# A change to a kernel

A Trainium2 kernel in Tile for eight cores. Each change is traced through the code before it is run; then its result is given, and at the end why.

## The inputs

From the reference program:

~~~python
kernel_name = 'mk_adaln_d1_jaxref_r8_cdbb3a'
~~~

The reference program's inputs, by name, type and shape, before any split over the cores:

~~~text
L0_attn_x: bfloat16 [4, 512, 256]
L0_attn_wq: bfloat16 [256, 256]
L0_attn_bq: bfloat16 [256]
L0_attn_wk: bfloat16 [256, 256]
L0_attn_bk: bfloat16 [256]
L0_attn_wv: bfloat16 [256, 256]
L0_attn_bv: bfloat16 [256]
L0_attn_wg: bfloat16 [256, 256]
L0_attn_bg: bfloat16 [256]
L0_attn_wo: bfloat16 [256, 256]
L0_attn_bo: bfloat16 [256]
L0_attn_gn_w: bfloat16 [256]
L0_attn_gn_b: bfloat16 [256]
L0_attn_gamma: bfloat16 [16]
L0_ffn_gate_kernel: bfloat16 [256, 8]
L0_ffn_w0_kernel: bfloat16 [8, 256, 512]
L0_ffn_w1_kernel: bfloat16 [8, 256, 512]
L0_ffn_wo_kernel: bfloat16 [8, 512, 256]
L0_c: bfloat16 [4, 256]
L0_wmod: bfloat16 [256, 1536]
~~~

## The kernel

This version passes the check below. Parts that the changes do not touch are left out, as marked.

~~~python
import concourse.bass as bass
import concourse.tile as tile
from concourse import mybir
from concourse.libnrt import (
    PhysicalAddress,
    get_dma_mask_from_physical,
    logical_to_physical_core_id,
)
F32 = mybir.dt.float32
BF = mybir.dt.bfloat16
I32 = mybir.dt.int32
U32 = mybir.dt.uint32
ALU = mybir.AluOpType
ACT = mybir.ActivationFunctionType
ENG = mybir.EngineType
EPS = 1e-5
C = 96
FB = 4
def input_shard_spec():
    b = ("core_a", "core_b")
    spec = {"L0_attn_x": (b, None, None), "L0_c": (b, None)}
    for n in ("wq", "wk", "wv", "wg"):
        spec["L0_attn_" + n] = (None, "hbm")
    for n in ("bq", "bk", "bv", "bg", "gn_w", "gn_b", "gamma"):
        spec["L0_attn_" + n] = ("hbm",)
    return spec
def kernel(tc, ins, outs):
    nc = tc.nc
    A = {k.replace("L0_", "").replace("attn_", "").replace("ffn_", "f_"): v[:] for k, v in ins.items()}
    out = outs[0][:]
    pid = nc.partition_id()
    hh = pid % 2
    with (
        tc.sbuf_pool(name="cst", bufs=1) as cst,
        tc.sbuf_pool(name="wts", bufs=1) as wts,
        tc.sbuf_pool(name="act", bufs=1) as act,
        tc.sbuf_pool(name="rot", bufs=2) as rot,
    ):
        def wview(n):
# ... lines 40 to 46 stand in the diff
            wmv = A["wmod"].rearrange("(k p) n -> p k n", p=128)
            nc.scalar.dma_start(wmod[:, :, 0:512], wmv[:, :, 0:512])
            xb = act.tile([128, 4, 256], BF, name="xb")
# ... lines 50 to 66 stand in the diff
            nc.sync.dma_start(wo[:, 1, :], A["wo"][bass.ds(128 - hh * 128, 128), :])
            xo = act.tile([128, 2, 256], BF, name="xo")
            nc.sync.dma_start(xo[:], A["x"][0, bass.ds(hh * 256, 256), :].rearrange("(t p) d -> p t d", p=128))
            w0 = wts.tile([128, 8, 2, 512], BF, name="w0")
            w1 = wts.tile([128, 8, 2, 512], BF, name="w1")
            w2 = wts.tile([128, 8, 4, 256], BF, name="w2")
            bob = cst.tile([128, 256], BF, name="bob")
            gk = wts.tile([128, 2, 8], BF, name="gk")
            nc.vector.memset(bob[:].bitcast(U32), 0)
            nc.sync.dma_start(bob[0:1, :], A["bo"].rearrange("(o n) -> o n", o=1))
            nc.sync.dma_start(gk[:], A["f_gate_kernel"].rearrange("(k p) n -> p k n", p=128))
            for e in range(8):
                nc.sync.dma_start(w0[:, e], A["f_w0_kernel"][e].rearrange("(k p) n -> p k n", p=128))
                nc.sync.dma_start(w1[:, e], A["f_w1_kernel"][e].rearrange("(k p) n -> p k n", p=128))
                nc.sync.dma_start(w2[:, e], A["f_wo_kernel"][e].rearrange("(k p) n -> p k n", p=128))
            idr = cst.tile([128, 8, 128], BF, name="idr")
# ... lines 83 to 112 stand in the diff
            G = act.tile([128, 512], BF, name="G")
# ... lines 114 to 130 stand in the diff
            xn = act.tile([128, 4, 256], BF, name="xn")
            for t in range(4):
                nc.vector.bn_stats(st[:, t, :], xb[:, t, :])
                nc.vector.bn_aggr(mv[:, t, :], st[:, t, :])
                if t % 2:
# ... lines 136 to 150 stand in the diff
                nc.gpsimd.affine_select(out=tv, in_=tv, pattern=[[16, 8], [0, 16]], compare_op=ALU.is_ge,
                                        fill=0.0, base=15, channel_multiplier=-1)
            def vdiag(c):
                return vb[:, c, 0:8 * 144].rearrange("p (h x) -> p h x", x=144)[:, :, 0:16]
# ... lines 155 to 169 stand in the diff
            gsg = act.tile([128, 512], F32, name="gsg")
            wos = wts.tile([128, 2, 256], BF, name="wos")
            bog = act.tile([128, 256], BF, name="bog")
# ... lines 173 to 184 stand in the diff
                        for k in range(2):
                            nc.tensor.matmul(pm[:, j:j + 1], wmod[:, k, off:off + 128], sc[:, k:k + 1],
# ... lines 187 to 206 stand in the diff
                        nc.tensor.matmul(pk[:], wkv[:, k, 0:128], hT[:, k, hs_[h]], start=(k == 0), stop=(k == 1))
                    nc.vector.tensor_scalar(kT[:, hs_[h]], pk[:], colf[:, 1:2], None, ALU.add)
                def projq(h):
                    pq = pp.tile([128, 256], F32, name="pq%d" % h, tag="pp")
                    for k in range(2):
# ... lines 212 to 224 stand in the diff
                                                dk8.unsqueeze(2).to_broadcast([128, 8, 16]), ALU.mult)
                def projg(h):
# ... lines 227 to 233 stand in the diff
                    if c == 0:
                        nc.vector.tensor_tensor(sb_[:, 0, :], pu[:], bd[:], ALU.mult)
                    else:
                        um = rot.tile([128, 128], F32, name="um")
                        nc.vector.tensor_tensor(um[:], pu[:], bd[:], ALU.mult)
# ... lines 239 to 253 stand in the diff
                        nc.tensor.matmul(pr[:, cs], sb_[:, c - 1, :], qd[:, cs], start=True, stop=False)
# ... lines 255 to 330 stand in the diff
                    pa = PhysicalAddress.from_phys(pp_, node_id=arm.node_id_4)
                    mask = get_dma_mask_from_physical(arm.pa.phys, pp_)
# ... lines 333 to 338 stand in the diff
                rs3 = act.tile([128, 2], F32, name="rs3")
                xn2 = act.tile([128, 2, 256], BF, name="xn2")
                for t in range(2):
                    nc.tensor.matmul(pas[t][:], ones[:], bog[:], start=True, stop=False)
                    nc.tensor.matmul(pas[t][:], ident[:], xo[:, t, :], start=False, stop=False)
                    nc.tensor.matmul(pas[t][:], G[:, bass.ds(hh * 256 + t * 128, 128)], wos[:, 0, :], start=False, stop=False)
                for t in range(2):
                    nc.tensor.matmul(pas[t][:], Gr[:, t * 128:(t + 1) * 128], wos[:, 1, :], start=False, stop=True)
                    nc.vector.bn_stats(st3[:, t, :], pas[t][:])
                    nc.vector.bn_aggr(mv3[:, t, :], st3[:, t, :])
                    nc.vector.tensor_scalar(rs3[:, t:t + 1], mv3[:, t, 1:2], EPS, None, ALU.add)
                    nc.gpsimd.tensor_tensor(rs3[:, t:t + 1], rs3[:, t:t + 1], mhalf[:, 0:1], ALU.pow)
                    nc.scalar.activation(x1[:, t, :], pas[t][:], ACT.Copy)
                for t in range(2):
                    nc.vector.tensor_scalar(xn2[:, t, :], pas[t][:], mv3[:, t, 0:1], rs3[:, t:t + 1], ALU.subtract, ALU.mult)
            with (
                tc.psum_pool(name="pq", bufs=2) as pq,
                tc.manual_schedule(),
            ):
                h2T = act.tile([128, 2, 256], BF, name="h2T")
                pt2 = [pq.tile([128, 2, 128], BF, name="pt2%d" % t, tag="y") for t in range(2)]
                pl = pq.tile([128, 2, 8], F32, name="pl", tag="a")
                for t in range(2):
                    for k in range(2):
                        nc.tensor.transpose(pt2[t][:, k, :], xn2[:, t, k * 128:(k + 1) * 128], ident[:])
                for t in range(2):
                    cs = slice(t * 128, (t + 1) * 128)
                    for k in range(2):
                        if t == 0:
                            nc.scalar.activation(h2T[:, k, cs], pt2[t][:, k, :], ACT.Identity, bias=modc[:, 4 + k:5 + k], scale=modc[:, 6 + k:7 + k])
                        else:
                            nc.vector.tensor_scalar(h2T[:, k, cs], pt2[t][:, k, :], modc[:, 6 + k:7 + k], modc[:, 4 + k:5 + k], ALU.mult, ALU.add)
                    for k in range(2):
                        nc.tensor.matmul(pl[:, t, :], h2T[:, k, cs], gk[:, k, :], start=(k == 0), stop=(k == 1))
                m8 = act.tile([128, 2, 8], F32, name="m8")
                i8 = act.tile([128, 2, 8], U32, name="i8")
                for t in range(2):
                    nc.vector.max(m8[:, t, :], pl[:, t, :])
                for t in range(2):
                    nc.vector.max_index(i8[:, t, :], m8[:, t, :], pl[:, t, :])
                eq = act.tile([128, 2, 2, 8], F32, name="eq")
                for t in range(2):
                    nc.vector.tensor_tensor(eq[:, t], it8[:].unsqueeze(1).to_broadcast([128, 2, 8]),
                                            i8[:, t, 0:2].unsqueeze(2).to_broadcast([128, 2, 8]), ALU.is_equal)
                sel = act.tile([128, 2, 8], BF, name="sel")
                nc.vector.tensor_tensor(sel[:], eq[:, :, 0, :], eq[:, :, 1, :], ALU.add)
                psr = pq.tile([128, 2, 8], F32, name="psr", tag="b")
                nc.tensor.matmul(psr[:, 0, :], tri[:], sel[:, 0, :], start=True, stop=True)
                nc.tensor.matmul(psr[:, 1, :], ones[:], sel[:, 0, :], start=True, stop=False)
                nc.tensor.matmul(psr[:, 1, :], tri[:], sel[:, 1, :], start=False, stop=True)
                dm = act.tile([128, 2], F32, name="dm")
                nc.vector.tensor_tensor(dm[:], m8[:, :, 0], m8[:, :, 1], ALU.subtract)
                th = act.tile([128, 2], F32, name="th")
                nc.scalar.activation(th[:], dm[:], ACT.Tanh, scale=0.5)
                slot = act.tile([128, 2, 8], BF, name="slot")
                nc.vector.tensor_tensor(slot[:], psr[:], sel[:], ALU.mult)
                P = act.tile([128, 2, 8, C], BF, name="P")
                Pw = act.tile([128, 2, 8, C], BF, name="Pw")
                comb = act.tile([128, 2, 8], F32, name="comb")
                w12 = act.tile([128, 2, 2], F32, name="w12")
                def pbuild(a, b):
                    for t in range(2):
                        nc.vector.tensor_tensor(P[:, t, a:b, :], itc[:].unsqueeze(1).to_broadcast([128, b - a, C]),
                                                slot[:, t, a:b].unsqueeze(2).to_broadcast([128, b - a, C]), ALU.is_equal)
                def weights():
                    nc.vector.tensor_scalar(w12[:, :, 0], th[:], 0.5, 0.5, ALU.mult, ALU.add)
                    nc.vector.tensor_scalar(w12[:, :, 1], th[:], -0.5, 0.5, ALU.mult, ALU.add)
                    nc.vector.tensor_tensor(eq[:].rearrange("p t j e -> p (t j) e"), eq[:].rearrange("p t j e -> p (t j) e"),
                                            w12[:].rearrange("p t j -> p (t j)").unsqueeze(2).to_broadcast([128, 4, 8]), ALU.mult)
                    nc.vector.tensor_tensor(comb[:], eq[:, :, 0, :], eq[:, :, 1, :], ALU.add)
                def pwbuild(g):
                    for t in range(2):
                        nc.gpsimd.tensor_tensor(Pw[:, t, 4 * g:4 * g + 4, :], P[:, t, 4 * g:4 * g + 4, :],
                                                comb[:, t, 4 * g:4 * g + 4].unsqueeze(2).to_broadcast([128, 4, C]), ALU.mult)
                xgT = act.tile([128, 2, 8, C], BF, name="xgT")
                PT = act.tile([C, 8, 256], BF, name="PT")
                po = [pq.tile([128, 256], F32, name="po%d" % t, tag="o") for t in range(2)]
                inters = {}
                ys = {}
                def gath(a, b):
                    es = slice(a, b)
                    for k, tag in ((0, "a"), (1, "b")):
                        pg_ = pq.tile([128, b - a, C], F32, name="pg%d%d" % (a, k), tag=tag)
                        for t in range(2):
                            nc.tensor.matmul(pg_[:], xn2[:, t, k * 128:(k + 1) * 128], P[:, t, es, :], start=(t == 0), stop=(t == 1))
                        if k == 0:
                            nc.scalar.activation(xgT[:, k, es, :], pg_[:], ACT.Identity, bias=modc[:, 4 + k:5 + k], scale=modc[:, 6 + k:7 + k])
                        else:
                            nc.vector.tensor_scalar(xgT[:, k, es, :], pg_[:], modc[:, 6 + k:7 + k], modc[:, 4 + k:5 + k], ALU.mult, ALU.add)
                def ptr(g):
                    ptt = pq.tile([C, 4, 256], BF, name="ptt%d" % g, tag="y")
                    for j in range(4):
                        for t in range(2):
                            nc.tensor.transpose(ptt[:, j, t * 128:(t + 1) * 128], Pw[:, t, 4 * g + j, :], ident[:])
                    nc.scalar.activation(PT[:, 4 * g:4 * g + 4, :], ptt[:], ACT.Copy)
                def ffn(e):
                    p0 = pq.tile([128, 4, C], F32, name="p0%d" % e, tag="a")
                    p1 = pq.tile([128, 4, C], F32, name="p1%d" % e, tag="b")
# ... lines 437 to 440 left out
                    s0 = rot.tile([128, 4, C], BF, name="s0%d" % e, tag="s0")
                    nc.scalar.activation(s0[:], p0[:], ACT.Silu)
                    inters[e] = rot.tile([128, 4, C], BF, name="in%d" % e, tag="inter")
                    nc.vector.tensor_tensor(inters[e][:], p1[:], s0[:], ALU.mult)
                def yout(e):
                    py = pq.tile([C, 256], F32, name="py%d" % e, tag="y")
                    for m in range(4):
                        nc.tensor.matmul(py[:], inters[e][:, m, :], w2[:, e, m, :], start=(m == 0), stop=(m == 3))
                    ys[e] = rot.tile([C, 256], BF, name="ys%d" % e, tag="ys")
                    nc.vector.tensor_tensor(ys[e][:], py[:], gab[0:C, 256:512], ALU.mult)
# ... lines 451 to 457 left out
                def overflow():
                    nv = nc.values_load(cnt[127:128, 0:1], min_val=0, max_val=256)
                    with tc.If(nv > C, preferred_fallthrough_block=False):
                        cov = act.tile([128, 2, 8], F32, name="cov")
                        nc.vector.tensor_scalar(cov[:], slot[:], float(C) + 0.5, None, ALU.is_ge)
                        nc.vector.tensor_tensor(cov[:], cov[:], comb[:], ALU.mult)
                        with tc.For_i(0, 8) as e:
                            inter = rot.tile([128, 4, 256], BF, name="fint", tag="fint")
                            for m in range(4):
                                p0 = pq.tile([128, 256], F32, name="fp0%d" % m, tag="a")
                                p1 = pq.tile([128, 256], F32, name="fp1%d" % m, tag="b")
                                for w, p in ((w0, p0), (w1, p1)):
                                    for k in range(2):
                                        nc.tensor.matmul(p[:], w[:, bass.ds(e, 1), k, m * 128:(m + 1) * 128].rearrange("p o n -> p (o n)"), h2T[:, k, :],
                                                         start=(k == 0), stop=(k == 1))
                                s0 = rot.tile([128, 256], BF, name="fs0%d" % m, tag="fs0")
                                nc.scalar.activation(s0[:], p0[:], ACT.Silu)
                                nc.vector.tensor_tensor(inter[:, m, :], p1[:], s0[:], ALU.mult)
                            for t in range(2):
                                py = pq.tile([128, 256], F32, name="fpy%d" % t, tag="y")
                                for m in range(4):
                                    nc.tensor.matmul(py[:], inter[:, m, t * 128:(t + 1) * 128], w2[:, bass.ds(e, 1), m, :].rearrange("p o n -> p (o n)"),
                                                     start=(m == 0), stop=(m == 3))
                                yg = rot.tile([128, 256], F32, name="fyg%d" % t, tag="fyg")
                                nc.vector.tensor_tensor(yg[:], py[:], gab[:, 256:512], ALU.mult)
                                nc.vector.scalar_tensor_tensor(x1[:, t, :], yg[:], cov[:, t, bass.ds(e, 1)], x1[:, t, :], ALU.mult, ALU.add)
# ... lines 484 to 510 left out
                for t in range(2):
                    nc.vector.tensor_tensor(ob[:, t * 256:(t + 1) * 256], po[t][:], x1[:, t, :], ALU.add)
# ... lines 513 to 528 left out
~~~

## The check

Each version is built for the chip and then run in the instruction-level simulator with its race detector on. The run must end, and the outputs must be finite and agree with the reference within bounds. A version can fail by a data race, a semaphore race, a deadlock, NaN or inf, wrong values, a read of memory that it has not written, or a refusal by the build. The simulator fills memory that was never written with NaN and refuses most reads of bytes that still belong to an earlier tile. Tile gives a tile its slot at its first write; tiles of one tag take their slots in the order in which the code first writes them, while other ready work may be reordered; a deadlock over slots is found when the kernel is built.

## Change 1, to the kernel above

~~~diff
--- before.py
+++ after.py
@@ -40,7 +40,6 @@
             return A[n].rearrange("(k p) n -> p k n", p=128)
         with tc.manual_schedule():
             growb = cst.tile([128, 8], BF, name="growb")
-            nc.scalar.dma_start(growb[:], A["gamma"].partition_broadcast(128))
             cT = cst.tile([128, 2], BF, name="cT")
             nc.scalar.dma_start(cT[:], A["c"].rearrange("o (k p) -> p (o k)", p=128), allow_slow_non_contiguous=True)
             wmod = wts.tile([128, 2, 1536], BF, name="wmod")
@@ -50,17 +49,20 @@
             xv = A["x"][0].rearrange("(t p) d -> p t d", p=128)
             for h in range(2):
                 nc.sync.dma_start(xb[:, 2 * h:2 * h + 2, :], xv[:, 2 * h:2 * h + 2, :])
+            nc.sync.dma_start(growb[:], A["gamma"].partition_broadcast(128))
             wqT = wts.tile([128, 2, 128], BF, name="wqT")
             wkv = wts.tile([128, 2, 256], BF, name="wkv")
             wgT = wts.tile([128, 2, 128], BF, name="wgT")
             nc.sync.dma_start(wkv[:, :, 0:128], wview("wk"))
             nc.sync.dma_start(wqT[:], wview("wq"))
             nc.sync.dma_start(wkv[:, :, 128:256], wview("wv"))
-            nc.sync.dma_start(wgT[:], wview("wg"))
             brow = cst.tile([128, 256], BF, name="brow")
+            ones = cst.tile([128, 128], BF, name="ones")
+            nc.vector.memset(ones[:], 1.0)
             nc.vector.memset(brow[:].bitcast(U32), 0)
             nc.sync.dma_start(brow[0:1, 0:128], A["bk"].rearrange("(o n) -> o n", o=1))
             nc.sync.dma_start(brow[0:1, 128:256], A["bv"].rearrange("(o n) -> o n", o=1))
+            nc.sync.dma_start(wgT[:], wview("wg"))
             nc.sync.dma_start(wmod[:, :, 512:1536], wmv[:, :, 512:1536])
             wo = wts.tile([128, 2, 256], BF, name="wo")
             nc.sync.dma_start(wo[:, 0, :], A["wo"][bass.ds(hh * 128, 128), :])
@@ -83,30 +85,28 @@
             nc.vector.memset(idr[:].rearrange("p h n -> p (h n)").bitcast(U32), 0x3F803F80)
             ident = cst.tile([128, 128], BF, name="ident")
             nc.vector.memset(ident[:], 1.0)
-            ones = cst.tile([128, 128], BF, name="ones")
-            nc.vector.memset(ones[:], 1.0)
+            cols = cst.tile([128, 6], BF, name="cols")
+            colf = cst.tile([128, 6], F32, name="colf")
+            gsrc = A["gamma"]
+            def colload(i, n):
+                nc.gpsimd.dma_start(cols[:, i:i + 1], A[n].rearrange("(p o) -> p o", o=1), allow_slow_non_contiguous=True)
+            colload(0, "bq")
+            colload(1, "bk")
+            nc.gpsimd.dma_start(cols[:, 2:3], bass.AP(gsrc.tensor, gsrc.offset, [[1, 8], [0, 16], [1, 1]]),
+                                allow_slow_non_contiguous=True)
+            nc.gpsimd.affine_select(out=ident[:], in_=ident[:], pattern=[[1, 128]], compare_op=ALU.is_equal,
+                                    fill=0.0, base=0, channel_multiplier=-1)
             nc.gpsimd.affine_select(out=idr[:], in_=idr[:], pattern=[[0, 8], [1, 128]], compare_op=ALU.is_equal,
-                                    fill=0.0, base=0, channel_multiplier=-1)
-            nc.gpsimd.affine_select(out=ident[:], in_=ident[:], pattern=[[1, 128]], compare_op=ALU.is_equal,
                                     fill=0.0, base=0, channel_multiplier=-1)
             ipar = cst.tile([128, 2], I32, name="ipar")
             nc.gpsimd.iota(ipar[:], pattern=[[0, 2]], base=0, channel_multiplier=1)
-            cols = cst.tile([128, 6], BF, name="cols")
-            gsrc = A["gamma"]
-            for i, n in enumerate(("bq", "bk", "bg", "gn_w", "gn_b")):
-                nc.gpsimd.dma_start(cols[:, i:i + 1], A[n].rearrange("(p o) -> p o", o=1), allow_slow_non_contiguous=True)
-                if i == 1:
-                    nc.gpsimd.dma_start(cols[:, 5:6], bass.AP(gsrc.tensor, gsrc.offset, [[1, 8], [0, 16], [1, 1]]),
-                                        allow_slow_non_contiguous=True)
             mhalf = cst.tile([128, 2], F32, name="mhalf")
             nc.vector.memset(mhalf[:], -0.5)
-            tri = cst.tile([128, 128], BF, name="tri")
-            itc = cst.tile([128, C], BF, name="itc")
-            it8 = cst.tile([128, 8], U32, name="it8")
-            nc.gpsimd.iota(it8[:], pattern=[[1, 8]], base=0, channel_multiplier=0, allow_small_or_imprecise_dtypes=True)
-            bd = cst.tile([128, 128], BF, name="bd")
-            bda = cst.tile([128, 128], F32, name="bda")
             zr = cst.tile([128, 128], F32, name="zr")
+            nc.vector.memset(zr[:], 0.0)
+            epsr = cst.tile([128, 4], F32, name="epsr")
+            nc.vector.memset(epsr[:], 0.0)
+            nc.vector.memset(epsr[:, 1:2], EPS)
             vb = act.tile([128, 4, 8 * 128 + 128], BF, name="vb")
             nc.vector.memset(vb[:, 0, :].bitcast(U32), 0)
             Gr = act.tile([128, 256], BF, name="Gr")
@@ -114,17 +114,16 @@
             ob = act.tile([128, 512], BF, name="ob")
             F = act.tile([128, 8, 512], BF, name="F")
             x1 = act.tile([128, 2, 256], F32, name="x1")
-            mpar = cst.tile([128, 2], F32, name="mpar")
             D = cst.tile([128, 8, 128], BF, name="D")
             gsc = cst.tile([128, 8, 128], BF, name="gsc")
             sc = cst.tile([128, 2], BF, name="sc")
             nc.scalar.activation(sc[:], cT[:], ACT.Silu)
+            for g in range(2):
+                nc.scalar.activation(gsc[:, 4 * g:4 * g + 4, :], growb[:, 4 * g:4 * g + 4].unsqueeze(2).to_broadcast([128, 4, 128]), ACT.Copy)
             def dscan(hs):
                 nc.vector.memset(gsc[:, hs, 0:1], 0.0)
                 nc.vector.tensor_tensor_scan(D[:, hs].rearrange("p h n -> p (h n)"), gsc[:, hs].rearrange("p h n -> p (h n)"),
                                              idr[:, hs].rearrange("p h n -> p (h n)"), 0.0, ALU.mult, ALU.add)
-            for g in range(2):
-                nc.scalar.activation(gsc[:, 4 * g:4 * g + 4, :], growb[:, 4 * g:4 * g + 4].unsqueeze(2).to_broadcast([128, 4, 128]), ACT.Copy)
             st = act.tile([128, 4, 6], F32, name="st")
             mv = act.tile([128, 4, 2], F32, name="mv")
             rs = act.tile([128, 4], F32, name="rs")
@@ -136,15 +135,24 @@
                     ts = slice(t - 1, t + 1)
                     nc.vector.tensor_scalar(rs[:, ts], mv[:, ts, 1], EPS, None, ALU.add)
                     nc.gpsimd.tensor_tensor(rs[:, ts], rs[:, ts], mhalf[:], ALU.pow)
+            colload(3, "bg")
+            colload(4, "gn_w")
+            colload(5, "gn_b")
+            nc.gpsimd.memset(vb[:, 1, :].bitcast(U32), 0)
             nc.gpsimd.memset(F[:].rearrange("p r n -> p (r n)").bitcast(U32), 0)
-            nc.gpsimd.memset(tri[:], 1.0)
-            nc.gpsimd.memset(zr[:], 0.0)
-            nc.gpsimd.affine_select(out=tri[:], in_=tri[:], pattern=[[1, 128]], compare_op=ALU.is_ge,
-                                    fill=0.0, base=0, channel_multiplier=-1)
-            nc.gpsimd.iota(itc[:], pattern=[[1, C]], base=1, channel_multiplier=0, allow_small_or_imprecise_dtypes=True)
+            mpar = cst.tile([128, 2], F32, name="mpar")
+            nc.vector.tensor_scalar(ipar[:], ipar[:], 4, 1, ALU.logical_shift_right, ALU.bitwise_and)
+            nc.vector.tensor_copy(mpar[:, 1:2], ipar[:, 0:1])
+            nc.vector.tensor_scalar(mpar[:, 0:1], mpar[:, 1:2], -1.0, 1.0, ALU.mult, ALU.add)
+            bd = cst.tile([128, 128], BF, name="bd")
+            bda = cst.tile([128, 128], F32, name="bda")
+            tri = cst.tile([128, 128], BF, name="tri")
+            itc = cst.tile([128, C], BF, name="itc")
+            it8 = cst.tile([128, 8], U32, name="it8")
             scb = cst.tile([128, 2, 128], BF, name="scb")
             modc = cst.tile([128, 8], F32, name="modc")
-            def sel(t):
+            def sel(t, v):
+                nc.gpsimd.memset(t[:], v)
                 tv = t[:].rearrange("p (a b) -> p a b", b=16)
                 nc.gpsimd.affine_select(out=tv, in_=tv, pattern=[[-16, 8], [0, 16]], compare_op=ALU.is_ge,
                                         fill=0.0, base=0, channel_multiplier=1)
@@ -155,15 +163,13 @@
             dk8 = D[:, :, 127]
             Dq = cst.tile([128, 128], F32, name="Dq")
             g128 = Dq[:, 127:128]
-            colf = cst.tile([128, 6], F32, name="colf")
             bqe = cst.tile([128, 2], F32, name="bqe")
             hT = act.tile([128, 2, 512], BF, name="hT")
             qeo = act.tile([128, 2, 512], BF, name="qeo")
-            qT = act.tile([128, 512], BF, name="qT")
             qd = act.tile([128, 512], BF, name="qd")
             kT = act.tile([128, 512], BF, name="kT")
             gT = act.tile([128, 512], BF, name="gT")
-            kd = act.tile([128, 4, 128], BF, name="kd")
+            kd = act.tile([128, 3, 128], BF, name="kd")
             sb_ = act.tile([128, 3, 128], BF, name="sb_")
             st2 = act.tile([128, 4, 6], F32, name="st2")
             gab = act.tile([128, 512], F32, name="gab")
@@ -173,12 +179,18 @@
         with tc.collective(replica_groups=[list(range(8))], shared_outs=[Gr[:], F[:]], sems=3) as cc:
             with (
                 tc.psum_pool(name="ps1", bufs=1) as ps1,
+                tc.psum_pool(name="ps2", bufs=2) as ps2,
                 tc.psum_pool(name="pp", bufs=3) as pp,
                 tc.manual_schedule(),
             ):
-                psc = ps1.tile([128, 4, 512], F32, name="psc")
+                pr = ps1.tile([128, 512], F32, name="pr")
                 am = [rot.tile([128, 8, 128], BF, name="am%d" % c, tag="am") for c in range(4)]
-                s3 = [rot.tile([128, 256], BF, name="s3%d" % c, tag="s3") for c in range(4)]
+                s3 = [rot.tile([128, 512], BF, name="s3%d" % c, tag="s3") for c in range(3)]
+                hs_ = [slice(0, 256), slice(256, 512)]
+                def warm(n):
+                    for i in range(n):
+                        nc.tensor.matmul(pr[:, 0:256].rearrange("p (a n) -> p a n", a=2), ones[:],
+                                         ones[:].unsqueeze(1).to_broadcast([128, 2, 128]), start=True, stop=True)
                 def modcols(j0, offs):
                     pm = pp.tile([128, 4], F32, name="pm%d" % j0, tag="pp")
                     for j, off in enumerate(offs):
@@ -187,20 +199,16 @@
                                              start=(k == 0), stop=(k == 1))
                     nc.vector.tensor_copy(modc[:, j0:j0 + 2], pm[:, 0:2])
                     nc.vector.tensor_scalar_add(modc[:, j0 + 2:j0 + 4], pm[:, 2:4], 1.0)
-                for i in range(9):
-                    nc.tensor.matmul(psc[:, i % 4, 0:256].rearrange("p (a n) -> p a n", a=2), ones[:],
-                                     ones[:].unsqueeze(1).to_broadcast([128, 2, 128]), start=True, stop=True)
-                hs_ = [slice(0, 256), slice(256, 512)]
                 def norm(h):
                     for u in (2 * h, 2 * h + 1):
                         nc.vector.tensor_scalar(xn[:, u, :], xb[:, u, :], mv[:, u, 0:1], rs[:, u:u + 1], ALU.subtract, ALU.mult)
                 def transp(h):
                     pt = pp.tile([128, 2, 256], BF, name="pt%d" % h, tag="pp")
-                    for t in range(2):
-                        for k in range(2):
+                    for k in range(2):
+                        for t in range(2):
                             nc.tensor.transpose(pt[:, k, t * 128:(t + 1) * 128], xn[:, 2 * h + t, k * 128:(k + 1) * 128], ident[:])
-                    nc.scalar.activation(hT[:, 0, hs_[h]], pt[:, 0, :], ACT.Identity, bias=modc[:, 0:1], scale=modc[:, 2:3])
-                    nc.scalar.activation(hT[:, 1, hs_[h]], pt[:, 1, :], ACT.Identity, bias=modc[:, 1:2], scale=modc[:, 3:4])
+                    for k in range(2):
+                        nc.scalar.activation(hT[:, k, hs_[h]], pt[:, k, :], ACT.Identity, bias=modc[:, k:k + 1], scale=modc[:, 2 + k:3 + k])
                 def projk(h):
                     pk = pp.tile([128, 256], F32, name="pk%d" % h, tag="pp")
                     for k in range(2):
@@ -212,13 +220,18 @@
                         nc.tensor.matmul(pq[:], wqT[:, k, :], hT[:, k, hs_[h]], start=(k == 0), stop=(k == 1))
                     for par in range(2):
                         nc.scalar.activation(qeo[:, par, hs_[h]], pq[:], ACT.Identity, bias=bqe[:, par:par + 1], scale=mpar[:, par:par + 1])
-                    nc.vector.scalar_tensor_tensor(qd[:, hs_[h]].rearrange("p (c n) -> p c n", n=128), pq[:].rearrange("p (c n) -> p c n", n=128),
-                                                   colf[:, 0:1], Dq[:].unsqueeze(1).to_broadcast([128, 2, 128]), ALU.add, ALU.mult)
+                    return pq
+                def qdec(h, pq):
+                    n0 = 1 - h
+                    nc.vector.scalar_tensor_tensor(qd[:, h * 256 + n0 * 128:h * 256 + 256].rearrange("p (c n) -> p c n", n=128),
+                                                   pq[:, n0 * 128:256].rearrange("p (c n) -> p c n", n=128),
+                                                   colf[:, 0:1], Dq[:].unsqueeze(1).to_broadcast([128, 2 - n0, 128]), ALU.add, ALU.mult)
                 def projkv(c):
                     pkv = pp.tile([128, 256], F32, name="pkv%d" % c, tag="pp")
-                    for k in range(2):
-                        nc.tensor.matmul(pkv[:], hT[:, k, c * 128:(c + 1) * 128], wkv[:, k, :], start=(k == 0), stop=False)
-                    nc.tensor.matmul(pkv[:], ones[:], brow[:], start=False, stop=True)
+                    o = 0 if c < 3 else 128
+                    for k in range(2):
+                        nc.tensor.matmul(pkv[:, o:256], hT[:, k, c * 128:(c + 1) * 128], wkv[:, k, o:256], start=(k == 0), stop=False)
+                    nc.tensor.matmul(pkv[:, o:256], ones[:], brow[:, o:256], start=False, stop=True)
                     nc.scalar.activation(vdiag(c), pkv[:, 128:256].rearrange("p (h x) -> p h x", x=16), ACT.Copy)
                     if c < 3:
                         nc.vector.tensor_tensor(kd[:, c, :].rearrange("p (h x) -> p h x", x=16), pkv[:, 0:128].rearrange("p (h x) -> p h x", x=16),
@@ -227,7 +240,7 @@
                     pg = pp.tile([128, 256], F32, name="pg%d" % h, tag="pp")
                     for k in range(2):
                         nc.tensor.matmul(pg[:], wgT[:, k, :], hT[:, k, hs_[h]], start=(k == 0), stop=(k == 1))
-                    nc.scalar.activation(gT[:, hs_[h]], pg[:], ACT.Silu, bias=colf[:, 2:3])
+                    nc.scalar.activation(gT[:, hs_[h]], pg[:], ACT.Silu, bias=colf[:, 3:4])
                 def state(c):
                     pu = pp.tile([128, 128], F32, name="pu%d" % c, tag="pp")
                     nc.tensor.matmul(pu[:], kd[:, c, :], vdiag(c), start=True, stop=True)
@@ -239,15 +252,18 @@
                         nc.vector.scalar_tensor_tensor(sb_[:, c, :], sb_[:, c - 1, :], g128, um[:], ALU.mult, ALU.add)
                 def scores(c):
                     cs = slice(c * 128, (c + 1) * 128)
-                    o = (c % 2) * 256
-                    for i in range(4):
+                    pA = ps2.tile([128, 4, 128], F32, name="psA%d" % c, tag="sA")
+                    pB = ps2.tile([128, 4, 128], F32, name="psB%d" % c, tag="sB")
+                    for i in (0, 2, 1, 3):
                         r = slice(32 * i, 32 * i + 32)
-                        nc.tensor.matmul(psc[:, i, o:o + 256].rearrange("p (a n) -> p a n", a=2), kT[r, cs], qeo[r, :, cs], start=True, stop=True,
+                        nc.tensor.matmul((pA, pB)[i // 2][:, 2 * (i % 2):2 * (i % 2) + 2, :], kT[r, cs], qeo[r, :, cs], start=True, stop=True,
                                          tile_position=(32 * i, 0))
-                    nc.scalar.activation(s3[c][:], psc[:, 3, o:o + 256], ACT.Copy)
-                    nc.vector.tensor_tensor(am[c][:, 0:6, :].rearrange("p (i a) n -> p i (a n)", a=2), psc[:, 0:3, o:o + 256],
-                                            D[:, 0:6, :].rearrange("p (i a) n -> p i (a n)", a=2), ALU.mult)
-                    nc.gpsimd.tensor_tensor(am[c][:, 6:8, :].rearrange("p a n -> p (a n)"), s3[c][:], D[:, 6:8, :].rearrange("p a n -> p (a n)"), ALU.mult)
+                    nc.vector.tensor_tensor(am[c][:, 0:4, :], pA[:], D[:, 0:4, :], ALU.mult)
+                    if c == 3:
+                        nc.vector.tensor_tensor(am[c][:, 4:8, :], pB[:], D[:, 4:8, :], ALU.mult)
+                    else:
+                        nc.scalar.activation(s3[c][:], pB[:].rearrange("p a n -> p (a n)"), ACT.Copy)
+                        nc.gpsimd.tensor_tensor(am[c][:, 4:8, :].rearrange("p a n -> p (a n)"), s3[c][:], D[:, 4:8, :].rearrange("p a n -> p (a n)"), ALU.mult)
                 def retn(c):
                     cs = slice(c * 128, (c + 1) * 128)
                     if c:
@@ -255,76 +271,78 @@
                     for h in range(8):
                         nc.tensor.matmul(pr[:, cs], vb[:, c, h * 128:(h + 1) * 128], am[c][:, h, :], start=(c == 0 and h == 0), stop=(h == 7))
                     nc.vector.bn_stats(st2[:, c, :], pr[:, cs])
-                pr = ps1.tile([128, 512], F32, name="pr")
+                def modrow(g):
+                    gs = slice(g * 256, g * 256 + 256)
+                    off = (512, 1280)[g]
+                    pgm = pp.tile([128, 256], F32, name="pgm%d" % g, tag="pp")
+                    for k in range(2):
+                        nc.tensor.matmul(pgm[:], scb[:, k, :], wmod[:, k, off:off + 256], start=(k == 0), stop=(k == 1))
+                    nc.scalar.activation(gab[:, gs], pgm[:], ACT.Abs, scale=2.0)
+                    nc.vector.tensor_scalar(gsg[:, gs], pgm[:], 0.0, 0.5, ALU.is_ge, ALU.subtract)
+                    nc.vector.scalar_tensor_tensor(gab[:, gs], gab[:, gs], 0.5, gsg[:, gs], ALU.max, ALU.mult)
+                warm(14)
+                modcols(0, (0, 128, 256, 384))
                 norm(0)
-                modcols(0, (0, 128, 256, 384))
                 transp(0)
                 dscan(slice(0, 4))
                 norm(1)
-                nc.vector.tensor_scalar(ipar[:], ipar[:], 4, 1, ALU.logical_shift_right, ALU.bitwise_and)
-                nc.vector.tensor_copy(mpar[:, 1:2], ipar[:, 0:1])
-                nc.vector.tensor_scalar(mpar[:, 0:1], mpar[:, 1:2], -1.0, 1.0, ALU.mult, ALU.add)
-                nc.vector.tensor_copy(colf[:], cols[:])
+                nc.vector.tensor_copy(colf[:, 0:3], cols[:, 0:3])
                 nc.vector.tensor_scalar(bqe[:], mpar[:], colf[:, 0:1], None, ALU.mult)
+                warm(5)
+                projk(0)
+                pq0 = projq(0)
+                nc.vector.tensor_tensor_scan(Dq[:], colf[:, 2:3].to_broadcast([128, 128]), zr[:], 1.0, ALU.mult, ALU.add)
+                transp(1)
+                qdec(0, pq0)
                 dscan(slice(4, 8))
-                projk(0)
-                nc.vector.tensor_tensor_scan(Dq[:], colf[:, 5:6].to_broadcast([128, 128]), zr[:], 1.0, ALU.mult, ALU.add)
-                projq(0)
-                transp(1)
                 scores(0)
+                nc.vector.tensor_copy(scb[:], sc[:].unsqueeze(2).to_broadcast([128, 2, 128]))
+                projk(1)
+                pq1 = projq(1)
                 projkv(0)
-                nc.vector.memset(vb[:, 1, :].bitcast(U32), 0)
-                nc.gpsimd.memset(bd[:], 1.0)
-                sel(bd)
+                nc.vector.tensor_copy(colf[:, 3:6], cols[:, 3:6])
+                sel(bd, 1.0)
+                qdec(1, pq1)
+                scores(1)
                 projkv(1)
-                projk(1)
-                projq(1)
-                scores(1)
+                nc.gpsimd.memset(vb[:, 2:4, :].rearrange("p c n -> p (c n)").bitcast(U32), 0)
                 state(0)
-                nc.gpsimd.memset(vb[:, 2:4, :].rearrange("p c n -> p (c n)").bitcast(U32), 0)
                 retn(0)
                 projkv(2)
+                scores(2)
                 projkv(3)
-                scores(2)
                 state(1)
                 retn(1)
+                sel(bda, 1.0 / 16.0)
+                modrow(0)
+                scores(3)
                 projg(0)
-                scores(3)
-                nc.vector.tensor_copy(scb[:], sc[:].unsqueeze(2).to_broadcast([128, 2, 128]))
-                pgm = pp.tile([128, 512], F32, name="pgm", tag="pp")
-                for g, off in enumerate((512, 1280)):
-                    for k in range(2):
-                        nc.tensor.matmul(pgm[:, g * 256:(g + 1) * 256], scb[:, k, :], wmod[:, k, off:off + 256], start=(k == 0), stop=(k == 1))
-                nc.scalar.activation(gab[:], pgm[:], ACT.Abs, scale=2.0)
-                nc.vector.tensor_scalar(gsg[:], pgm[:], 0.0, 0.5, ALU.is_ge, ALU.subtract)
-                nc.vector.scalar_tensor_tensor(gab[:], gab[:], 0.5, gsg[:], ALU.max, ALU.mult)
                 state(2)
-                nc.gpsimd.memset(bda[:], -1.0 / 16.0)
-                sel(bda)
                 nc.gpsimd.tensor_tensor(wos[:], wo[:], gab[:, 0:256].unsqueeze(1).to_broadcast([128, 2, 256]), ALU.mult)
                 retn(2)
                 projg(1)
                 retn(3)
-                mv2 = act.tile([128, 2], F32, name="mv2")
-                nc.vector.bn_aggr(mv2[:], st2[:])
+                mv2 = act.tile([128, 3], F32, name="mv2")
+                pst = pp.tile([128, 3], F32, name="pst", tag="pp")
+                nc.tensor.matmul(pst[:], bda[:], epsr[:, 0:3], start=True, stop=False)
+                nc.vector.bn_aggr(mv2[:, 0:2], st2[:])
                 nc.vector.scalar_tensor_tensor(mv2[:, 1:2], mv2[:, 0:1], mv2[:, 0:1], mv2[:, 1:2], ALU.mult, ALU.add)
-                pst = pp.tile([128, 2], F32, name="pst", tag="pp")
-                nc.tensor.matmul(pst[:], bda[:], mv2[:], start=True, stop=True)
-                gm = act.tile([128, 2], F32, name="gm")
+                nc.vector.tensor_scalar(mv2[:, 2:3], mv2[:, 0:1], -1.0, None, ALU.mult)
+                nc.tensor.matmul(pst[:], bda[:], mv2[:], start=False, stop=True)
+                ab = act.tile([128, 3], F32, name="ab")
+                gm = act.tile([128, 3], F32, name="gm")
                 nc.vector.tensor_copy(gm[:], pst[:])
-                ab = act.tile([128, 3], F32, name="ab")
-                nc.vector.scalar_tensor_tensor(ab[:, 2:3], gm[:, 0:1], gm[:, 0:1], gm[:, 1:2], ALU.mult, ALU.add)
-                nc.vector.tensor_scalar(ab[:, 2:3], ab[:, 2:3], -1.0, EPS, ALU.mult, ALU.add)
+                nc.vector.scalar_tensor_tensor(ab[:, 2:3], gm[:, 0:1], gm[:, 2:3], gm[:, 1:2], ALU.mult, ALU.add)
                 nc.gpsimd.tensor_tensor(ab[:, 2:3], ab[:, 2:3], mhalf[:, 0:1], ALU.pow)
                 nc.gpsimd.tensor_tensor(bog[:], bob[:], gab[:, 0:256], ALU.mult)
-                nc.vector.tensor_tensor(ab[:, 0:1], ab[:, 2:3], colf[:, 3:4], ALU.mult)
-                nc.vector.scalar_tensor_tensor(ab[:, 1:2], gm[:, 0:1], ab[:, 0:1], colf[:, 4:5], ALU.mult, ALU.add)
+                nc.vector.tensor_tensor(ab[:, 0:1], ab[:, 2:3], colf[:, 4:5], ALU.mult)
+                nc.vector.scalar_tensor_tensor(ab[:, 1:2], gm[:, 2:3], ab[:, 0:1], colf[:, 5:6], ALU.mult, ALU.add)
                 rn = act.tile([128, 512], BF, name="rn")
-                nc.scalar.activation(rn[:, 0:256], pr[:, 0:256], ACT.Identity, bias=ab[:, 1:2], scale=ab[:, 0:1])
-                nc.scalar.activation(rn[:, 256:512], pr[:, 256:512], ACT.Identity, bias=ab[:, 1:2], scale=ab[:, 0:1])
-                nc.vector.tensor_tensor(G[:, 0:256], rn[:, 0:256], gT[:, 0:256], ALU.mult)
-                nc.vector.tensor_tensor(G[:, 256:512], rn[:, 256:512], gT[:, 256:512], ALU.mult)
+                for h in range(2):
+                    nc.scalar.activation(rn[:, hs_[h]], pr[:, hs_[h]], ACT.Identity, bias=ab[:, 1:2], scale=ab[:, 0:1])
+                    nc.vector.tensor_tensor(G[:, hs_[h]], rn[:, hs_[h]], gT[:, hs_[h]], ALU.mult)
                 modcols(4, (768, 896, 1024, 1152))
+                modrow(1)
                 for arm in tc.SwitchCoreId([ENG.Pool]):
                     peer = arm.logical ^ 1
                     pp_ = logical_to_physical_core_id(peer, arm.node_id_4)
@@ -333,6 +351,11 @@
                     o = (peer % 2) * 256
                     cc.remote_dma(Gr[:], G[:, o:o + 256], remote_sem=cc.sems[0], pid=pa.pnc, routing_id=pa.rid, dma_engine_mask=mask)
                     cc.wait_inc(cc.sems[0], bin(mask).count("1"), acquire=[Gr[:]])
+                nc.gpsimd.iota(it8[:], pattern=[[1, 8]], base=0, channel_multiplier=0, allow_small_or_imprecise_dtypes=True)
+                nc.gpsimd.iota(itc[:], pattern=[[1, C]], base=1, channel_multiplier=0, allow_small_or_imprecise_dtypes=True)
+                nc.gpsimd.memset(tri[:], 1.0)
+                nc.gpsimd.affine_select(out=tri[:], in_=tri[:], pattern=[[1, 128]], compare_op=ALU.is_ge,
+                                        fill=0.0, base=0, channel_multiplier=-1)
                 pas = [pp.tile([128, 256], F32, name="pa%d" % t, tag="pp") for t in range(2)]
                 st3 = act.tile([128, 2, 6], F32, name="st3")
                 mv3 = act.tile([128, 2, 2], F32, name="mv3")
~~~

### Trace

1. The hunks in order.
- Loads: `growb` moves from the scalar queue to sync, `wgT` goes after the `brow` rows, and `ones` is filled earlier.
- Constants: `cols` is renumbered (gamma in column 2; bg, gn_w, gn_b in 3 to 5). `colf` moves up, `zr` is filled on Vector, and `epsr` is new.
- `gsc` activations move before `dscan`.
- Pool work: three late `colload` calls; `vb[:, 1]` is cleared on Pool; `sel` takes a value; on Vector, `mpar` is computed earlier.
- Tiles: `qT` is gone, `kd` has 3 chunks, and `s3` is three tiles of 512.
- PSUM: `psc` (4 banks) gives way to `ps2` with tags sA and sB, bufs=2; `pr` moves to the front; `warm` writes `pr`.
- Functions: `projq` is split into `projq` and `qdec`, `projkv(3)` is narrowed, `scores` is rewritten, and `modrow` is new.
- Tail: the phase order changes, `pst` becomes a two-matmul group of width 3, and `it8`, `itc`, `tri` are built after the exchange.

2. Columns. `colload(0, "bq")`, `colload(1, "bk")` and the gamma DMA fill 0:3 before `nc.vector.tensor_copy(colf[:, 0:3], cols[:, 0:3])`. The other three fill 3:6 before the second copy. Readers: bq at 0, bk at 1, gamma at 2 (the `Dq` scan), bg at `colf[:, 3:4]` in `projg`, gn_w at 4:5, gn_b at 5:6. The first `projg` follows the second copy. Every renumbered index has its writer.

3. Constants. `ipar` is filled by iota before the shift; `mpar` is complete before `bqe`. `zr` is zeroed before the `Dq` scan. `growb` is loaded before the Scalar copies into `gsc`, and `dscan` overwrites column 0 after them. `ones` is filled before `warm` and `projkv`. `sel(bd, 1.0)` fills `bd` before `state(0)`, and `sel(bda, 1.0 / 16.0)` fills `bda` before `pst`. `it8`, `itc` and `tri` have their first readers in the later pool. Nothing is read early.

4. PSUM space. `pr` is 512 fp32, one bank. sA and sB tiles are 4*128*4 = 2048 bytes, one bank each, two bufs: 4 banks. `pp` has 3. The sum is 1 + 4 + 3 = 8, exactly the 8 banks that the Trainium skill's PSUM page gives. It fits.

5. Slots of `pp`, bufs=3. Order: pm0 (slot 0), pt0 (1), pk0 (2), pq0 (0), pt1 (1). Could `pq0`, held until `qdec(0, pq0)`, block something before that call? `pt1` takes the slot of pt0, whose Scalar readers come earlier in the code. Then pk1 (2), pq1 (0), pkv0 (1), and `qdec(1, pq1)` is written before pkv1 (2) and pu0 (0). The held tile is read before its slot is wanted, so there is no cycle.

6. Slots of `rot`. `am` has four tiles over two slots: am0, am1, then `retn(0)`, then am2 in `scores(2)`; `retn(1)`, then am3 in `scores(3)`. `s3[2]` needs the Pool multiply of chunk 0, issued inside `scores(0)`. For c=3 the branch never indexes `s3`. sA and sB of chunk 2 reuse those of chunk 0 after Vector and Scalar have read them. The rotation closes.

7. Narrowed ranges. `qdec(0)` has n0=1 and writes `qd[:, 128:256]`; `qdec(1)` has n0=0 and writes 256:512. `retn` reads `qd` only for c of 1 to 3. `projkv(3)` writes `pkv[:, 128:256]`, the only columns that `vdiag(3)` takes; `kd` is written for c<3 and read by `state(0..2)`. Nothing unwritten is read. Pool takes `s3` and `D`, both SBUF, so its multiply is legal.

8. Statistics. `pst` accumulates bda times `epsr` and bda times `mv2` = [m, E2, -m], with bda 1/16 within each head. The result is [m, E2+EPS, -m]. Then `gm0*gm2 + gm1` is var+EPS; `ab1 = gm2*ab0 + gn_b` is right. The first matmul starts the group, the second has `start=False`, and no other group opens in that bank between them. The algebra holds.

9. `pr` as scratch. `warm` writes `pr[:, 0:256]` twice before `retn(0)`, whose h=0 matmul has start=True and overwrites. Each later `retn(c)` starts with the `sb_` matmul and follows a closed group, so the cleared bits hurt nothing. All these matmuls use the full array, in issue order. This closes.

10. `modrow`. g=0 writes `gab[:, 0:256]` before `wos` and `bog` read it; g=1 writes 256:512 before the feed-forward part. `scb` is copied before `modrow(0)`. `wmod` columns 512:768 and 1280:1536 are loaded. Clean.

11. `scores` destinations. `for i in (0, 2, 1, 3)` writes `(pA, pB)[i // 2][:, 2 * (i % 2):2 * (i % 2) + 2, :]` with `tile_position=(32 * i, 0)`. Trip 1: rows 0:32 into pA bytes 0 to 1023. Trip 2: rows 64:96 into pB bytes 0 to 1023. Trip 3: rows 32:64 into pA bytes 1024 to 2047. Trip 4: rows 96:128 into pB bytes 1024 to 2047. The removed lines wrote `psc[:, i, o:o + 256]`, where i selects a bank of 2048 bytes, so each row tile had a bank of its own.

12. Does the second start=True in pA harm the first? It clears bits of the whole bank, not data, and neither group accumulates further. The values survive that.

13. Does anything keep row tiles 0 and 1 apart in time on pA? Each streams 256 columns over all four output quadrants. The Trainium skill's TensorE page says matmuls on different row groups run concurrently, with starts about 4 ns apart. With tile 2 between them, tile 1 starts about 8 ns after tile 0, while 256 columns take over 100 ns even warm. The order 0, 2, 1, 3 only shifts the start.

14. Could in-order completion order them? That rule fixes the order of starts and ends, not disjoint write intervals. The Trainium skill's PSUM page says different row tiles may not access one bank at the same time, that software must synchronise them, and that such writes raise a collision at four or more columns. Both matmuls sit on one engine, where only queue order stands between them; no wait appears between trips. pB has the same pair, 2 and 3. The suspicion stands for every call, c=0 to 3.

15. Weighing. Columns, slots, bank count, algebra and first writes all close. What remains is two row tiles writing one PSUM bank with nothing between them, met first in `scores(0)`. It is in the code on every schedule; the doubt is whether the detector counts two matmuls of one queue as unordered. If it does not, the version should pass, since the stored values are right. The forecast is a PSUM bank conflict.

Verdict before the run: it fails with a data race (chance of passing: 42 in 100).

### Result

The version failed with a data race.

~~~text
concourse.bass_interp.WorkerRaceCondition: Worker process crashed during simulation: 1 (exit code 1), 2 (exit code 1), 3 (exit code 1), 4 (exit code 1), 5 (exit code 1), 6 (exit code 1), 7 (exit code 1), 8 (exit code 1)
Worker 1 raised bass_rust.PsumBankConflict: PSUM bank conflict (core 0): PE WRITE(psA0_342) and the earlier PE WRITE(psA0_342) both use PSUM bank 1, partitions 0-31, and nothing orders them: the earlier instruction is PE instruction #80 and engine PE is only synchronized with PE instructions through #70. PSUM collision: two Tensor Engine matmuls from different row tiles (stationary operands at SBUF partitions 0 and 32, tiling mode 32x128) write the same PSUM bank quadrant (partitions 0-127 and 0-127) without ordering. The PE array runs different row tiles of one tiling mode concurrently; on tr [cut]
Prior Instruction I-344 :  PE Matmult wait:S[Activation_88]>=7 out=[dt.float32@psA0_342_set:[[512, 128], [1, 256]]] in=[dt.bfloat16@qeo_243_set:[[1024, 32], [512, 2], [1, 128]], dt.bfloat16@kT_245_set:[[512, 32], [1, 128]]] start_tensor_calc=True stop_tensor_calc=True tile_size=(32, 128) tile_position=(0, 0) ldweights=False  layer=timed_kernel
Current Instruction I-346 :  PE Matmult out=[dt.float32@psA0_342_set+256:[[512, 128], [1, 256]]] in=[dt.bfloat16@qeo_243_set+32768:[[1024, 32], [512, 2], [1, 128]], dt.bfloat16@kT_245_set+16384:[[512, 32], [1, 128]]] start_tensor_calc=True stop_tensor_calc=True tile_size=(32, 128) tile_position=(32, 0) ldweights=False  update:S[PE_88]+=3 layer=timed_kernel
Prior Instruction Traceback:
File "kernel.py", line 298, in kernel
scores(0)
File "kernel.py", line 259, in scores
nc.tensor.matmul((pA, pB)[i // 2][:, 2 * (i % 2):2 * (i % 2) + 2, :], kT[r, cs], qeo[r, :, cs], start=True, stop=True,
~~~

## Trying a fix

Steps 11 and 13 found it: I-344 and I-346 are trips 1 and 3 of `scores(0)`, row tiles at partitions 0 and 32, both in `psA0`, bank 1, the second at +256; the cut message shows no order. Each row tile, pB's too, needs its own bank.

~~~diff
--- before.py
+++ after.py
@@ -180,5 +180,5 @@
             with (
                 tc.psum_pool(name="ps1", bufs=1) as ps1,
-                tc.psum_pool(name="ps2", bufs=2) as ps2,
+                tc.psum_pool(name="ps2", bufs=1) as ps2,
                 tc.psum_pool(name="pp", bufs=3) as pp,
                 tc.manual_schedule(),
@@ -253,15 +253,17 @@
                 def scores(c):
                     cs = slice(c * 128, (c + 1) * 128)
-                    pA = ps2.tile([128, 4, 128], F32, name="psA%d" % c, tag="sA")
-                    pB = ps2.tile([128, 4, 128], F32, name="psB%d" % c, tag="sB")
+                    pA = ps2.tile([128, 2, 512], F32, name="psA%d" % c, tag="sA")
+                    pB = ps2.tile([128, 2, 512], F32, name="psB%d" % c, tag="sB")
                     for i in (0, 2, 1, 3):
                         r = slice(32 * i, 32 * i + 32)
-                        nc.tensor.matmul((pA, pB)[i // 2][:, 2 * (i % 2):2 * (i % 2) + 2, :], kT[r, cs], qeo[r, :, cs], start=True, stop=True,
+                        nc.tensor.matmul((pA, pB)[i // 2][:, i % 2, 0:256].rearrange("p (a n) -> p a n", a=2), kT[r, cs], qeo[r, :, cs], start=True, stop=True,
                                          tile_position=(32 * i, 0))
-                    nc.vector.tensor_tensor(am[c][:, 0:4, :], pA[:], D[:, 0:4, :], ALU.mult)
+                    nc.vector.tensor_tensor(am[c][:, 0:4, :].rearrange("p (i a) n -> p i (a n)", a=2), pA[:, :, 0:256],
+                                            D[:, 0:4, :].rearrange("p (i a) n -> p i (a n)", a=2), ALU.mult)
                     if c == 3:
-                        nc.vector.tensor_tensor(am[c][:, 4:8, :], pB[:], D[:, 4:8, :], ALU.mult)
+                        nc.vector.tensor_tensor(am[c][:, 4:8, :].rearrange("p (i a) n -> p i (a n)", a=2), pB[:, :, 0:256],
+                                                D[:, 4:8, :].rearrange("p (i a) n -> p i (a n)", a=2), ALU.mult)
                     else:
-                        nc.scalar.activation(s3[c][:], pB[:].rearrange("p a n -> p (a n)"), ACT.Copy)
+                        nc.scalar.activation(s3[c][:].rearrange("p (i n) -> p i n", i=2), pB[:, :, 0:256], ACT.Copy)
                         nc.gpsimd.tensor_tensor(am[c][:, 4:8, :].rearrange("p a n -> p (a n)"), s3[c][:], D[:, 4:8, :].rearrange("p a n -> p (a n)"), ALU.mult)
                 def retn(c):
~~~

Each of the four row tiles now has its own 2048-byte bank. Two tags of two banks at bufs=1 take 4 banks, so the total stays 1 + 4 + 3 = 8. Each chunk now waits for the previous chunk's `pA` and `pB` readers, all earlier in the code, so no cycle forms. Heads keep their order and only written columns are read. A second fault hidden behind `scores(0)` is the main risk; a pass is likely. Chance of passing: 83 in 100.

The patched version passed the check.

The run confirms that one bank per row tile closes the conflict and that no second fault stops the check; the patched version was not run on a chip. The patch cures the fault, in pB as well as in pA. It gives up the two buffers per score tag, so the matmuls of `scores(c + 1)` into a tag wait for chunk c's readers of it. Half of each score bank stays unused.

## Why change 1 failed

The rule that decides is in the message and on the Trainium skill's PSUM page: different row tiles of one tiling mode run concurrently and may not write one bank quadrant unordered, and queue order is not enough. Before the change, `psc[:, i, o:o + 256]` gave each i a bank of its own.

The fault is real on a chip too: the page measured error 1004 for such pairs at four or more columns, and each matmul here writes 256.

The trace in hindsight. Steps 11, 13 and 14 decided it, with the pair that the message names. The word "twice" in step 9 counts the calls of `warm`, which issue 14 and 5 matmuls; its conclusion is the same. The result settles the doubt in step 15: the detector does treat two matmuls of one queue as unordered across row tiles of one tiling mode that write one bank quadrant. The pB pair (i=2 and 3) was not reported before the stop, but the layout was the same. The order 0, 2, 1, 3 stays in the patched version, which passed, so the fault lay in the destinations. The patched version keeps the lines of steps 2 to 10, apart from the score tiles, their bufs and the slices that read them.

To carry over. When score tiles are repacked into fewer PSUM banks, list for each bank and 32-partition quadrant the row tile of every matmul that writes it; two different row tiles of one tiling mode that write the same quadrants need separate banks, a real wait or an explicit drain, and disjoint columns or another matmul of that mode in between do not help.
